# A change to a kernel

A Trainium2 kernel in Tile. Each change is traced through the code before it is run; then its result is given, and at the end why.

## The inputs

From the reference program:

~~~python
kernel_name = 'mk_prb_d2_jaxref_r8_9c1601'
~~~

The reference program's inputs, by name, type and shape:

~~~text
L0_attn_hidden_states: float32 [2, 1024, 256]
L0_attn_q_w: float32 [256, 256]
L0_attn_q_b: float32 [256]
L0_attn_k_w: float32 [256, 256]
L0_attn_k_b: float32 [256]
L0_attn_v_w: float32 [256, 256]
L0_attn_v_b: float32 [256]
L0_attn_o_w: float32 [256, 256]
L0_attn_o_b: float32 [256]
L0_ffn_W_up: float32 [1024, 256]
L0_ffn_W_gate: float32 [1024, 256]
L0_ffn_W_down: float32 [256, 1024]
L1_attn_q_w: float32 [256, 256]
L1_attn_k_w: float32 [256, 256]
L1_attn_v_w: float32 [256, 256]
L1_attn_q_b: float32 [256]
L1_attn_k_b: float32 [256]
L1_attn_v_b: float32 [256]
L1_attn_out_w: float32 [256, 256]
L1_attn_out_b: float32 [256]
L1_ffn_SU_ug: float32 [256]
L1_ffn_SU_dp: float32 [1024]
L1_ffn_Wscale_ug: float32 [2048]
L1_ffn_Wscale_dp: float32 [256]
L1_ffn_W_up: float32 [1024, 256]
L1_ffn_W_gate: float32 [1024, 256]
L1_ffn_W_down: float32 [256, 1024]
~~~

## The kernel

This version passes the check below. Lines that stand in the diff are not repeated here, as marked.

~~~python
from contextlib import ExitStack
import numpy as np
import concourse.bacc as bacc
import concourse.bass as bass
import concourse.tile as tile
from concourse import mybir
from concourse._compat import with_exitstack
from concourse.bass_utils import run_bass_kernel_spmd
from concourse.masks import make_identity
F32 = mybir.dt.float32
F32R = mybir.dt.float32r
AF = mybir.ActivationFunctionType
ALU = mybir.AluOpType
AX = mybir.AxisListType
PSUM = bass.MemoryType.PSUM
PE = mybir.EngineType.PE
P = 128
B, S, D = 2, 1024, 256
NH, HD = 16, 16
E = 1024
NB = E // P
C = 512
NC = B * S // C
CT = C // P
BT = S // P
F = 256
HS = 32
VW = HD + 1
NG = 4
HH = NH // 2
LN_EPS = 1e-5
# ... lines 32 to 38 stand in the diff
    nc = tc.nc
    x_d = a["x"].rearrange("(t p) d -> p t d", p=P)
    out_d = out.rearrange("(t p) d -> p t d", p=P)
    const = ctx.enter_context(tc.tile_pool(name="const", bufs=1))
    small = ctx.enter_context(tc.tile_pool(name="small", bufs=4))
    ps = ctx.enter_context(tc.tile_pool(name="ps", bufs=1, space=PSUM))
    def pair(name):
        return ps.tile([P, 2, C], F32, tag="pair", name=name, bufs=2)
    def bank(name):
        return ps.tile([P, C], F32, tag="bank", name=name, bufs=3)
# ... lines 49 to 97 stand in the diff
        hid = []
        for e in range(NB):
            cols = slice(e * P, (e + 1) * P)
            pug = bank("pug").rearrange("p (w n) -> p w n", w=2)
            for w, weight in enumerate((first, second)):
                for k in range(2):
                    nc.tensor.matmul(
                        pug[:, w, :],
                        lhsT=weight[:, k, cols],
                        rhs=xnT[c][:, k, at : at + F],
                        start=(k == 0),
                        stop=(k == 1),
                    )
                    if (w, k) != (1, 1):
                        yield F * COL
            act = const.tile([P, F], F32, tag="act", name="act", bufs=3)
            nc.scalar.activation(act, pug[:, 0, :], AF.Tanh, scale=half_scale(e))
            nc.vector.scalar_tensor_tensor(act, act, 1.0, pug[:, 0, :], ALU.add, ALU.mult)
            h = const.tile([P, F], F32, tag="hid", name="hid", bufs=18)
            nc.vector.scalar_tensor_tensor(h, pug[:, 1, :], scale(e), act, ALU.mult, ALU.mult)
            hid.append(h)
            yield F * COL
        for j in range(F // P):
            t = at // P + j
            cols = slice(j * P, (j + 1) * P)
            py = bank("py")[:, 0:D]
            for e in range(NB):
                nc.tensor.matmul(py, lhsT=hid[e][:, cols], rhs=down[:, e, :], start=(e == 0), stop=(e == NB - 1))
                if e < NB - 1:
                    yield D * COL
            nc.vector.tensor_add(xc[c][:, t, :], py, xc[c][:, t, :])
            yield D * COL
# ... lines 130 to 245 stand in the diff
        x = xnT[c][:, :, at0 : at0 + F]
        xs = at.tile([P, 2, 2, F], F32R, tag="stage", name="xs")
        nc.scalar.copy(xs[:, 0], x)
        nc.vector.tensor_tensor(xs[:, 1], x, xs[:, 0], ALU.subtract)
        hid = []
        for e in range(NB):
            cols = slice(e * P, (e + 1) * P)
            pug = bank("pug").rearrange("p (w n) -> p w n", w=2)
            for w, weight in enumerate((wu, wg)):
                mm(pug[:, w, :], [(weight[:, k, cols], xs[:, s, k, :]) for k in range(2) for s in range(2)])
                if w == 0:
                    yield 4 * F * PASS
            act = const.tile([P, F], F32, tag="act", name="act", bufs=3)
            nc.scalar.activation(act, pug[:, 0, :], AF.Tanh, scale=su_half)
            nc.vector.scalar_tensor_tensor(act, act, 1.0, pug[:, 0, :], ALU.add, ALU.mult)
            nc.vector.scalar_tensor_tensor(act, pug[:, 1, :], sgd, act, ALU.mult, ALU.mult)
            h = [const.tile([P, F], F32R, tag="hid", name="hid", bufs=18) for _ in range(2)]
            nc.scalar.copy(h[0], act)
            nc.gpsimd.tensor_tensor(h[1], act, h[0], ALU.subtract)
            hid.append(h)
            yield 4 * F * PASS
        for j in range(F // P):
            t = at0 // P + j
            cols = slice(j * P, (j + 1) * P)
            py = bank("py")[:, 0:D]
            for e in range(NB):
                for s in range(2):
                    nc.tensor.matmul(
                        py, lhsT=hid[e][s][:, cols], rhs=wd[:, e, :], start=(e + s == 0), stop=(e + s == NB)
                    )
                if e < NB - 1:
                    yield 2 * D * PASS
# ... lines 278 to 295 stand in the diff
            qh[b, g], ql[b, g], kk[b, g] = th[:, i, :], tl[:, i, :], tk[:, i, :]
            va[b, g] = tv[:, :, 4 * i : 4 * i + 4, :]
        half = HD // 2
        w3 = slice(gg * 3 * P, (gg + 1) * 3 * P)
        bias = qkvb[:, w3]
        def lay_out(i, rot, ks):
            cols = slice(i * P, (i + 1) * P)
            pt = bank("pt").rearrange("p (g n) -> p g n", g=4)
            for g in range(2):
                q4 = rot[:, 4 * g : 4 * g + 4, :, :].rearrange("p h s d -> p (h s d)")
                nc.tensor.transpose(pt[:, g, :], q4, ident)
                k4 = ks[:, 4 * g : 4 * g + 4, :, :].bitcast(F32).rearrange("p h s d -> p (h s d)")
                nc.tensor.transpose(pt[:, 2 + g, :], k4, ident)
            nc.scalar.copy(th[:, :, cols], pt[:, 0:2, :])
            nc.vector.tensor_tensor(tl[:, :, cols], pt[:, 0:2, :], th[:, :, cols], ALU.subtract)
            nc.scalar.copy(tk[:, :, cols], pt[:, 2:4, :])
        last = None
        for i in range(BT):
            c, j = divmod(b * BT + i, CT)
            pqkv = bank("pqkv")[:, 0 : 3 * P]
            for k in range(2):
                nc.tensor.matmul(
                    pqkv,
                    lhsT=xnT[c][:, k, j * P : (j + 1) * P],
                    rhs=wqkv[:, k, w3],
                    start=(k == 0),
                    stop=(k == 1),
                )
                if k == 0:
                    yield 3 * P * COL
            qk = at.tile([P, 2 * HH, 2, half], F32, tag="qk", name="qk")
            nc.vector.tensor_add(qk.rearrange("p h t f -> p (h t f)"), pqkv[:, 0 : 2 * P], bias[:, 0 : 2 * P])
            nc.vector.tensor_add(
                tv[:, i, :, 0:HD],
                pqkv[:, 2 * P :].rearrange("p (h d) -> p h d", d=HD),
                bias[:, 2 * P :].rearrange("p (h d) -> p h d", d=HD),
            )
            cos, sin = (
                trig[:, i, s, :].unsqueeze(1).unsqueeze(1).to_broadcast([P, 2 * HH, 2, half]) for s in range(2)
            )
            qs = at.tile([P, 2 * HH, 2, half], F32, tag="qs", name="qs", bufs=1)
            nc.gpsimd.tensor_tensor(qs, qk, sin, ALU.mult)
            nc.vector.tensor_tensor(qk, qk, cos, ALU.mult)
            rot = at.tile([P, 2 * HH, 2, HD], F32, tag="rot", name="rot")
            twice = [P, 2 * HH, 2, half]
            a0, a1, b0, b1 = (t[:, :, h, :].unsqueeze(2).to_broadcast(twice) for t in (qk, qs) for h in range(2))
            nc.vector.tensor_tensor(rot[:, :, :, 0:half], a0, b1, ALU.subtract)
            nc.gpsimd.tensor_tensor(rot[:, :, :, half:], a1, b0, ALU.add)
            ks = at.tile([P, HH, 2, HD], F32R, tag="ks", name="ks")
            nc.scalar.copy(ks[:, :, 0, :], rot[:, HH:, 0, :])
            nc.gpsimd.tensor_tensor(ks[:, :, 1, :], rot[:, HH:, 1, :], ks[:, :, 0, :], ALU.subtract)
            yield 3 * P * COL
            if last is not None:
                lay_out(*last)
                yield 4 * P * TR
            last = (i, rot, ks)
        lay_out(*last)
        yield 4 * P * TR
    hm = load(const, "hadamard", a["hadamard"], [P, P])
    hneg = const.tile([P, P], F32, tag="hneg", name="hneg")
    nc.vector.tensor_scalar_mul(hneg, hm, -1.0)
    su_ug = load(const, "su_ug", a["su_ug"], [P, 2])
    su_dp = load(const, "su_dp", a["su_dp"], [P, NB])
    ws_dp = load_row(const, "ws_dp", D)
    nc.vector.tensor_scalar_mul(ws_ug[:, 0:NB], ws_ug[:, 0:NB], 1.0 / 16.0)
    nc.vector.tensor_scalar_mul(ws_ug[:, NB:], ws_ug[:, NB:], 0.5 / 16.0)
    nc.vector.tensor_mul(ws_ug[:, 0:NB], ws_ug[:, 0:NB], ws_ug[:, NB:])
    nc.vector.tensor_scalar_mul(su_dp, su_dp, 1.0 / 32.0)
    had = {}
    def hadamard_in(name, tag):
        eff = const.tile([P, 2, E], F32, tag=tag, name=f"eff_{name}")
        view = a[name].rearrange("(k p) n -> p k n", p=P)
        for n in range(E // C):
            cols = slice(n * C, (n + 1) * C)
            raw = at.tile([P, 2, C], F32, tag="stage", name="raw")
            nc.sync.dma_start(out=raw, in_=view[:, :, cols])
            for m in range(2):
                pw = bank("pw")
                for k, h in enumerate((hm, hneg if m else hm)):
                    nc.tensor.matmul(pw, lhsT=h, rhs=raw[:, k, :], start=(k == 0), stop=(k == 1))
                    if k == 0:
                        yield C * COL
                nc.vector.tensor_scalar_mul(eff[:, m, cols], pw, su_ug[:, m : m + 1])
                yield C * COL
        had[name] = eff
    def hadamard_down():
        wd1 = const.tile([P, NB, D], F32, tag="wC", name="wd1")
        view = a["wdT1"].rearrange("(k p) n -> p k n", p=P)
        for n in range(NB // 2):
            raw = at.tile([P, 2, D], F32, tag="stage", name="raw")
            nc.sync.dma_start(out=raw, in_=view[:, 2 * n : 2 * n + 2, :])
            pw = bank("pw")
            mm(pw, [(hm, raw.rearrange("p k n -> p (k n)"))])
            nc.vector.tensor_copy(wd1[:, 2 * n : 2 * n + 2, :].rearrange("p k n -> p (k n)"), pw)
            yield C * COL
        other = const.tile([P, NB, D], F32, tag="wB", name="had_wd")
        src, dst = wd1, other
        for h in (1, 2, 4):
            s4 = src.rearrange("p (a two b) n -> p a two (b n)", two=2, b=h)
            d4 = dst.rearrange("p (a two b) n -> p a two (b n)", two=2, b=h)
            nc.gpsimd.tensor_tensor(d4[:, :, 0, :], s4[:, :, 0, :], s4[:, :, 1, :], ALU.add)
            nc.gpsimd.tensor_tensor(d4[:, :, 1, :], s4[:, :, 0, :], s4[:, :, 1, :], ALU.subtract)
            src, dst = dst, src
        for e in range(NB):
            nc.vector.scalar_tensor_tensor(wd1[:, e, :], src[:, e, :], su_dp[:, e : e + 1], ws_dp, ALU.mult, ALU.mult)
        had["wdT1"] = wd1
    def hadamards():
        yield from hadamard_down()
        yield from hadamard_in("wgT1", "wA")
        yield from hadamard_in("wuT1", "wB")
    parts_left = [C // F + 1] * NC
    def part_done(c):
        parts_left[c] -= 1
        if parts_left[c] == 0:
            nc.sync.dma_start(out=out_d[:, c * CT : (c + 1) * CT, :], in_=xc[c])
    def ffn1(cc):
        yield from ffn(
            cc,
            had["wgT1"],
            had["wuT1"],
            lambda e: ws_ug[:, NB + e : NB + e + 1],
            lambda e: ws_ug[:, e : e + 1],
            had["wdT1"],
        )
        part_done(cc * F // C)
    units = [(b, g) for b in range(B) for g in range(NG)]
    rows = [slice(h * HS, (h + 1) * HS) for h in range(4)]
    peaks = {}
    STEPS = 32
    due = []
    def later(slots, f):
        due.append([slots, f])
    def tick():
        for d in due:
            d[0] -= 1
        ready = [d for d in due if d[0] <= 0]
        due[:] = [d for d in due if d[0] > 0]
        for _, f in ready:
            f()
    def burst(scores):
        for s in range(max(len(passes) for _, passes in scores)):
            for sc, passes in scores:
                if s < len(passes):
                    nc.tensor.matmul(
                        sc, lhsT=passes[s][0], rhs=passes[s][1], start=(s == 0), stop=(s == len(passes) - 1)
                    )
    def scores_of(u, j, sc):
        b, g = units[u]
        qt, r = divmod(j, 4)
        kh, p = divmod(r, 2)
        qs, ks = slice(qt * P, (qt + 1) * P), slice(kh * C, (kh + 1) * C)
        return [
            (sc[:, i, :], [(q[b, g][rows[2 * p + i], qs], kk[b, g][rows[2 * p + i], ks]) for q in (qh, ql)])
            for i in range(2)
        ]
    def scores_max(u, j, sc):
        qt, r = divmod(j, 4)
        kh, p = divmod(r, 2)
        n, t = divmod(qt, CT)
        if (u, n) not in peaks:
            peaks[u, n] = small.tile([P, CT, 2, 4], F32, tag="peak", name="peak")
        peak = peaks[u, n]
        nc.vector.tensor_reduce(peak[:, t, kh, 2 * p : 2 * p + 2], sc, AX.X, ALU.max, negate=True)
        if j % 16 == 15:
            nm = small.tile([P, CT, 4], F32, tag="nm", name="nm")
            nc.vector.tensor_tensor(nm, peak[:, :, 0, :], peak[:, :, 1, :], ALU.min)
            nc.gpsimd.tensor_copy(tops[n][:, :, :, 0], nm)
            nc.gpsimd.tensor_tensor(tops[n][:, :, :, 1], nm, tops[n][:, :, :, 0], ALU.subtract)
# ... lines 464 to 475 stand in the diff
        n, r = divmod(i, 16)
        ks, qs = slice(r // 2 * P, (r // 2 + 1) * P), slice(n * C, (n + 1) * C)
        made = []
        for k in range(2):
            r = rows[2 * p + k]
            keys = kk[b, g][r, ks]
            made.append(
                (sc[:, k, :], [(keys, qh[b, g][r, qs]), (keys, ql[b, g][r, qs]), (ones_r[r, :], mx[u][r, qs])])
# ... lines 484 to 490 stand in the diff
    def weigh(u, n, kt, pr):
        b, g = units[u]
        for h in range(4):
            nc.tensor.matmul(
                po[h * HS : h * HS + VW, :],
                lhsT=va[b, g][:, kt, h, :],
                rhs=pr[h // 2][:, h % 2, :],
                start=(kt == 0),
# ... lines 499 to 505 stand in the diff
        b, g = units[u]
        pt = bank("pt")
        for j in range(CT):
            nc.tensor.transpose(pt[:, j * P : (j + 1) * P], oT[:, j * P : (j + 1) * P], ident)
        p4 = pt.rearrange("p (t h s) -> p t h s", t=CT, h=4)
# ... lines 511 to 517 stand in the diff
            rz.unsqueeze(3).to_broadcast([P, CT, 4, HD]),
# ... lines 519 to 524 stand in the diff
        aT = at.tile([P, 2, C], F32, tag="stage", name="aT")
        for k in range(2):
            pt = bank("pt")
            for j in range(CT):
                nc.tensor.transpose(pt[:, j * P : (j + 1) * P], att[b, n][:, j, k * P : (k + 1) * P], ident)
            nc.vector.tensor_copy(aT[:, k, :], pt)
            yield CT * P * TR
        for j in range(CT):
            py = bank("py")[:, 0:D]
            mm(py, [(aT[:, k, j * P : (j + 1) * P], wo1[:, k, :]) for k in range(2)])
            nc.vector.tensor_add(xc[c][:, j, :], py, xc[c][:, j, :])
# ... lines 536 to 596 stand in the diff
                    scm, sce = pair("scm"), pair("sce")
                    burst(scores_of(u + 1, i + p, scm) + weights_of(u, i, 1 - p, sce))
                    scores_max(u + 1, i + p, scm)
                    prs.append(weights_exp(sce))
                    if p == 0:
# ... lines 602 to 613 stand in the diff
            burst([x for p in range(2) for x in weights_of(u, i, p, scs[p])])
# ... lines 615 to 628 stand in the diff
        h = np.block([[h, h], [h, -h]])
    head = np.arange(P) // HD
    mask = np.concatenate([head[:, None] == head[None, :], head[:, None] == np.arange(8)[None, :]], axis=1)
    inv = np.float32(1.0) / np.float32(10000.0) ** (np.arange(0, HD, 2, dtype=np.float32) / np.float32(HD))
    freq = np.arange(S, dtype=np.float32)[:, None] * inv[None, :]
    trig = np.stack([np.cos(freq), np.sin(freq)], axis=1).astype(np.float32)
    return {
        "hadamard": h.astype(np.float32),
        "mask": mask.astype(np.float32),
        "trig": trig.reshape(BT, P, 2, HD // 2).transpose(1, 0, 2, 3),
    }
def _layout(i):
    def cols(v):
        return v.reshape(-1, P).T
    def halves(kind):
        return np.concatenate([i[f"L1_attn_{n}_{kind}"][g * P : (g + 1) * P] for g in range(2) for n in "qkv"])
    return {
        "x": i["L0_attn_hidden_states"].reshape(B * S, D),
        "wqT0": i["L0_attn_q_w"].T,
        "wkvT0": np.concatenate([i["L0_attn_k_w"], i["L0_attn_v_w"]]).T,
        "qb0": cols(i["L0_attn_q_b"]),
        "kvb0": np.concatenate([i["L0_attn_k_b"], i["L0_attn_v_b"]]),
        "woT0": i["L0_attn_o_w"].T,
        "ob0": i["L0_attn_o_b"],
        "wuT0": i["L0_ffn_W_up"].T,
        "wgT0": i["L0_ffn_W_gate"].T,
        "wdT0": i["L0_ffn_W_down"].T,
        "wqkvT1": halves("w").T,
        "qkvb1": halves("b"),
        "woT1": i["L1_attn_out_w"].T,
        "ob1": i["L1_attn_out_b"],
        "su_ug": cols(i["L1_ffn_SU_ug"]),
        "su_dp": cols(i["L1_ffn_SU_dp"]),
        "ws_ug": cols(i["L1_ffn_Wscale_ug"]),
        "ws_dp": i["L1_ffn_Wscale_dp"],
        "wuT1": i["L1_ffn_W_up"].T,
        "wgT1": i["L1_ffn_W_gate"].T,
        "wdT1": i["L1_ffn_W_down"].T,
    }
def kernel(**inputs):
    given = {k: np.asarray(v) for k, v in inputs.items()}
    arrays = {k: np.ascontiguousarray(v) for k, v in {**_layout(given), **_constants()}.items()}
    nc = bacc.Bacc("TRN2", target_bir_lowering=False, num_devices=1)
    aps, sent = {}, {}
    for name, v in arrays.items():
        sent[f"in_{name}"] = v
        aps[name] = nc.dram_tensor(f"in_{name}", v.shape, mybir.dt.from_np(v.dtype), kind="ExternalInput").ap()
    out = nc.dram_tensor("out", (B * S, D), F32, kind="ExternalOutput").ap()
    with tile.TileContext(nc) as tc:
        tile_two_layers(tc, aps, out)
    r = run_bass_kernel_spmd(nc, [sent], core_ids=[0])
    return r.results[0]["out"].reshape(B, S, D)
~~~

## The check

Each version is built for the chip and then run in the instruction-level simulator with its race detector on. The run must end, and the outputs must be finite and agree with the reference within bounds. A version can fail by a data race, a semaphore race, a deadlock, NaN or inf, wrong values, a read of memory that it has not written, or a refusal by the build. The simulator fills memory that was never written with NaN and refuses most reads of bytes that still belong to an earlier tile. Tile gives a tile its slot at its first write; tiles of one tag take their slots in the order in which the code first writes them, while other ready work may be reordered; a deadlock over slots is found when the kernel is built.

## Change 1, to the kernel above

~~~diff
--- before.py
+++ after.py
@@ -32,7 +32,7 @@
 Z_EPS = 1e-6
 T_EPS = 1e-8
 COL = 4 / 2400
-PASS = 1 / 2400
+PASS = 1.1 / 2400
 TR = 2 / 2400
 @with_exitstack
 def tile_two_layers(ctx: ExitStack, tc: tile.TileContext, a: dict, out: bass.AP):
@@ -49,49 +49,55 @@
     po = ps.tile([P, C], F32, tag="po", name="po")
     nc.vector.memset(po, 0.0)
     def load(pool, name, view, shape, tag=None):
-        t = pool.tile(list(shape), F32, tag=tag or name, name=name)
+        tag, bufs = tag or (name, 1)
+        t = pool.tile(list(shape), F32, tag=tag, name=name, bufs=bufs)
         nc.sync.dma_start(out=t, in_=view)
         return t
     def load_w(pool, name, k, n, tag=None):
         return load(pool, name, a[name].rearrange("(k p) n -> p k n", p=P), [P, k // P, n], tag)
     def load_row(pool, name, n):
         return load(pool, name, a[name].partition_broadcast(P), [P, n])
-    xc = []
+    xc, xnT = [], []
     for c in range(NC):
-        t = const.tile([P, CT, D], F32, tag=f"x{c}", name=f"x{c}")
-        nc.sync.dma_start(out=t, in_=x_d[:, c * CT : (c + 1) * CT, :])
-        xc.append(t)
-    xnT = [const.tile([P, 2, C], F32, tag=f"xnT{c}", name=f"xnT{c}") for c in range(NC)]
+        xc.append(const.tile([P, CT, D], F32, tag=f"x{c}", name=f"x{c}"))
+        xnT.append(const.tile([P, 2, C], F32, tag=f"xnT{c}", name=f"xnT{c}"))
+    def load_x(c):
+        nc.sync.dma_start(out=xc[c], in_=x_d[:, c * CT : (c + 1) * CT, :])
     ident = const.tile([P, P], F32, tag="ident", name="ident")
     make_identity(nc, ident)
-    eps = const.tile([P, 1], F32, tag="eps", name="eps")
-    nc.vector.memset(eps, LN_EPS)
     ones = const.tile([P, P], F32, tag="ones", name="ones")
     nc.vector.memset(ones, 1.0)
     ones_r = const.tile([P, P], F32R, tag="ones_r", name="ones_r")
     nc.vector.tensor_copy(ones_r, ones)
+    minus_half = const.tile([P, CT], F32, tag="minus_half", name="minus_half")
+    nc.vector.memset(minus_half, -0.5)
     def mm(out_, pairs):
         for i, (lhsT, rhs) in enumerate(pairs):
             nc.tensor.matmul(out_, lhsT=lhsT, rhs=rhs, start=(i == 0), stop=(i == len(pairs) - 1))
-    def norm_T(pool, src, dst):
+    def norm_T(src, dst):
         stats = small.tile([P, CT, 6], F32, tag="stats", name="stats")
         mv = small.tile([P, CT, 2], F32, tag="mv", name="mv")
         for j in range(CT):
             nc.vector.bn_stats(stats[:, j, :], src[:, j, :])
             nc.vector.bn_aggr(mv[:, j, :], stats[:, j, :])
         rstd = small.tile([P, CT], F32, tag="rstd", name="rstd")
-        nc.scalar.activation(rstd, mv[:, :, 1], AF.Sqrt, bias=eps)
-        nc.vector.reciprocal(rstd, rstd)
-        xn = pool.tile([P, CT, D], F32, tag="stage", name="xn")
+        nc.vector.tensor_scalar_add(rstd, mv[:, :, 1], LN_EPS)
+        nc.gpsimd.tensor_tensor(rstd, rstd, minus_half, ALU.pow)
+        shift = small.tile([P, CT], F32, tag="shift", name="shift")
+        nc.vector.scalar_tensor_tensor(shift, mv[:, :, 0], -1.0, rstd, ALU.mult, ALU.mult)
+        xn = at.tile([P, CT, D], F32, tag="stage", name="xn")
         for j in range(CT):
-            nc.vector.tensor_scalar(
-                xn[:, j, :], src[:, j, :], mv[:, j, 0:1], rstd[:, j : j + 1], ALU.subtract, ALU.mult
+            nc.scalar.activation(
+                xn[:, j, :], src[:, j, :], AF.Identity, bias=shift[:, j : j + 1], scale=rstd[:, j : j + 1]
             )
         for k in range(2):
             pt = bank("pt")
             for j in range(CT):
                 nc.tensor.transpose(pt[:, j * P : (j + 1) * P], xn[:, j, k * P : (k + 1) * P], ident)
-            nc.vector.tensor_copy(dst[:, k, :], pt)
+            if k == 0:
+                nc.scalar.copy(dst[:, k, :], pt)
+            else:
+                nc.vector.tensor_copy(dst[:, k, :], pt)
             yield CT * P * TR
     def ffn(cc, first, second, half_scale, scale, down):
         c, at = divmod(cc * F, C)
@@ -130,116 +136,162 @@
     def run(gen):
         for _ in gen:
             pass
+    def chain(*gens):
+        for g in gens:
+            yield from g
+    def take(gen, n):
+        for _ in range(n):
+            yield next(gen)
+    def weave(first, second, share):
+        owed = 0.0
+        for cost in first:
+            yield cost
+            owed += cost * share / (1 - share)
+            while owed > 0:
+                more = next(second, None)
+                if more is None:
+                    break
+                owed -= more
+                yield more
+        yield from second
+    at = ctx.enter_context(tc.tile_pool(name="at", bufs=2))
+    l0 = ExitStack()
+    w0 = l0.enter_context(tc.tile_pool(name="w0", bufs=1))
+    sb = l0.enter_context(tc.tile_pool(name="sa", bufs=1))
+    load_x(0)
+    wq = load_w(w0, "wqT0", D, D)
+    qb = load(w0, "qb0", a["qb0"], [P, 2])
+    load_x(1)
+    wkv = load_w(w0, "wkvT0", D, 2 * D)
+    kvb = load_row(w0, "kvb0", 2 * D)
+    load_x(2)
+    load_x(3)
+    mask = load(w0, "mask", a["mask"], [P, P + 8])
+    raw0, tern = {}, {}
+    for n, k, m, t, r in (
+        ("wuT0", D, E, "wA", "qh"),
+        ("wgT0", D, E, "wB", "ql"),
+        ("wdT0", E, D, "wC", "kk"),
+    ):
+        raw0[n] = load(at, n, a[n].rearrange("(k p) n -> p k n", p=P), [P, k // P, m], tag=(r, 1))
+        tern[n] = const.tile([P, k // P, m], F32R, tag=t, name=f"t_{n}")
+    wo = load_w(w0, "woT0", D, D)
+    ob = load_row(w0, "ob0", D)
     wqkv = load_w(const, "wqkvT1", D, 3 * D)
     qkvb = load_row(const, "qkvb1", 3 * D)
+    trig = load(const, "trig", a["trig"], [P, BT, 2, HD // 2])
     wo1 = load_w(const, "woT1", D, D)
     ob1 = load_row(const, "ob1", D)
-    trig = load(const, "trig", a["trig"], [P, BT, 2, HD // 2])
-    l0 = ExitStack()
-    w0 = l0.enter_context(tc.tile_pool(name="w0", bufs=1))
-    sb = l0.enter_context(tc.tile_pool(name="sa", bufs=2))
-    wq = load_w(w0, "wqT0", D, D)
-    wkv = load_w(w0, "wkvT0", D, 2 * D)
-    qb = load(w0, "qb0", a["qb0"], [P, 2])
-    kvb = load_row(w0, "kvb0", 2 * D)
-    mask = load(w0, "mask", a["mask"], [P, P + 8])
-    wo = load_w(w0, "woT0", D, D)
-    ob = load_row(w0, "ob0", D)
-    raw0, tern = {}, {}
-    for n, k, m, t in (("wuT0", D, E, "wA"), ("wgT0", D, E, "wB"), ("wdT0", E, D, "wC")):
-        raw0[n] = sb.tile([P, k // P, m], F32, tag="raw", name=n)
-        nc.sync.dma_start(out=raw0[n], in_=a[n].rearrange("(k p) n -> p k n", p=P))
-        tern[n] = const.tile([P, k // P, m], F32R, tag=t, name=f"t_{n}")
     ws_ug = load(const, "ws_ug", a["ws_ug"], [P, 2 * NB])
     su_half = const.tile([P, 1], F32, tag="su_half", name="su_half")
     sgd = const.tile([P, 1], F32, tag="sgd", name="sgd")
-    for c in range(NC):
-        run(norm_T(sb, xc[c], xnT[c]))
-    for b in range(B):
-        qT0 = []
-        kp = sb.tile([P, BT, D], F32, tag="kp", name="kp", bufs=1)
-        va0 = sb.tile([P, BT, 2, P + 8], F32, tag="va0", name="va0")
-        nc.gpsimd.memset(va0[:, :, :, P:], 1.0)
-        chunks = range(b * NC // B, (b + 1) * NC // B)
-        for c in chunks:
-            q = sb.tile([P, 2, C], F32, tag="q", name="q", bufs=3)
-            pq = pair("pq")
-            for m in range(2):
-                mm(pq[:, m, :], [(wq[:, k, m * P : (m + 1) * P], xnT[c][:, k, :]) for k in range(2)])
-                r = sb.tile([P, C], F32, tag="r", name="r")
-                nc.scalar.activation(r, pq[:, m, :], AF.Relu, bias=qb[:, m : m + 1])
-                t = sb.tile([P, C], F32, tag="t", name="t")
-                nc.vector.tensor_scalar(t, pq[:, m, :], qb[:, m : m + 1], 0.0, ALU.add, ALU.min)
-                nc.scalar.activation(t, t, AF.Exp)
-                nc.gpsimd.tensor_tensor(q[:, m, :], r, t, ALU.add)
-            qT0.append(q)
-            kc = sb.tile([P, CT, D], F32, tag="kc", name="kc")
-            i0 = c * CT - b * BT
-            for j in range(0, CT, 2):
-                pkv = pair("pkv")
-                for i in range(2):
-                    cols = slice((j + i) * P, (j + i + 1) * P)
-                    mm(pkv[:, i, :], [(xnT[c][:, k, cols], wkv[:, k, :]) for k in range(2)])
-                    nc.vector.tensor_add(kc[:, j + i, :], pkv[:, i, 0:D], kvb[:, 0:D])
-                    nc.vector.tensor_add(
-                        va0[:, i0 + j + i, :, 0:P],
-                        pkv[:, i, D:].rearrange("p (g d) -> p g d", g=2),
-                        kvb[:, D:].rearrange("p (g d) -> p g d", g=2),
-                    )
-            t = sb.tile([P, CT, D], F32, tag="kt", name="kt", bufs=1)
-            nc.vector.tensor_scalar_min(t, kc, 0.0)
-            nc.scalar.activation(t, t, AF.Exp)
-            nc.vector.scalar_tensor_tensor(kp[:, i0 : i0 + CT, :], kc, 0.0, t, ALU.max, ALU.add)
-        kv = sb.tile([P, 2, P + 8], F32, tag="kv", name="kv")
+    q0, kp0, va0, kv0 = {}, {}, {}, {}
+    def project0(c):
+        b, i0 = c // 2, c % 2 * CT
+        if i0 == 0:
+            kp0[b] = sb.tile([P, BT, D], F32, tag="kp", name="kp")
+            va0[b] = sb.tile([P, BT, 2, P + 8], F32, tag="va0", name="va0")
+            nc.gpsimd.memset(va0[b][:, :, :, P:], 1.0)
+        q0[c] = sb.tile([P, 2, C], F32, tag="q", name="q", bufs=2)
+        pq = pair("pq")
+        for m in range(2):
+            mm(pq[:, m, :], [(wq[:, k, m * P : (m + 1) * P], xnT[c][:, k, :]) for k in range(2)])
+            e = sb.tile([P, C], F32, tag="e", name="e", bufs=2)
+            nc.scalar.activation(e, pq[:, m, :], AF.Exp, bias=qb[:, m : m + 1])
+            r = sb.tile([P, C], F32, tag="r", name="r", bufs=2)
+            nc.scalar.activation(r, pq[:, m, :], AF.Relu, bias=qb[:, m : m + 1])
+            nc.vector.scalar_tensor_tensor(q0[c][:, m, :], e, 1.0, r, ALU.min, ALU.add)
+            yield 2 * C * COL
+        kc = sb.tile([P, CT, D], F32, tag="kc", name="kc")
+        for j in range(0, CT, 2):
+            pkv = pair("pkv")
+            for i in range(2):
+                cols = slice((j + i) * P, (j + i + 1) * P)
+                mm(pkv[:, i, :], [(xnT[c][:, k, cols], wkv[:, k, :]) for k in range(2)])
+                yield 4 * D * COL
+            nc.vector.tensor_add(
+                kc[:, j : j + 2, :], pkv[:, :, 0:D], kvb[:, 0:D].unsqueeze(1).to_broadcast([P, 2, D])
+            )
+            for i in range(2):
+                nc.scalar.copy(
+                    va0[b][:, i0 + j + i, :, 0:P], pkv[:, i, D:].rearrange("p (g d) -> p g d", g=2)
+                )
+        ke = sb.tile([P, CT, D], F32, tag="ke", name="ke")
+        nc.scalar.activation(ke, kc, AF.Exp)
+        nc.scalar.activation(kc, kc, AF.Relu)
+        nc.vector.scalar_tensor_tensor(kp0[b][:, i0 : i0 + CT, :], ke, 1.0, kc, ALU.min, ALU.add)
+    def state0(b):
+        kv0[b] = sb.tile([P, 2, P + 8], F32, tag="kv", name="kv")
         for g in range(2):
             pk = bank("pk")
-            mm(pk[:, 0 : P + 8], [(kp[:, i, g * P : (g + 1) * P], va0[:, i, g, :]) for i in range(BT)])
-            nc.vector.tensor_mul(kv[:, g, :], pk[:, 0 : P + 8], mask)
-        for ci, c in enumerate(chunks):
-            att = sb.tile([P, CT, D], F32, tag="att0", name="att0")
+            for i in range(BT):
+                nc.tensor.matmul(
+                    pk[:, 0 : P + 8],
+                    lhsT=kp0[b][:, i, g * P : (g + 1) * P],
+                    rhs=va0[b][:, i, g, :],
+                    start=(i == 0),
+                    stop=(i == BT - 1),
+                )
+                if i < BT - 1:
+                    yield (P + 8) * COL
+            kv = kv0[b][:, g, :]
+            vb = kvb[:, D + g * P : D + (g + 1) * P]
+            nc.vector.scalar_tensor_tensor(kv[:, 0:P], vb, pk[:, P : P + 1], pk[:, 0:P], ALU.mult, ALU.add)
+            nc.vector.tensor_mul(kv[:, 0:P], kv[:, 0:P], mask[:, 0:P])
+            nc.vector.tensor_mul(kv[:, P:], pk[:, P : P + 8], mask[:, P:])
+            yield (P + 8) * COL
+    def attend0(c):
+        kv = kv0[c // 2]
+        att0 = sb.tile([P, CT, D], F32, tag="att0", name="att0")
+        for j in range(0, CT, 2):
+            pa = pair("pa")
+            pav = pa[:, :, 0 : 2 * (P + 8)].rearrange("p j (g n) -> p j g n", g=2)
+            for i in range(2):
+                for g in range(2):
+                    mm(pav[:, i, g, :], [(q0[c][:, g, (j + i) * P : (j + i + 1) * P], kv[:, g, :])])
+            yield 4 * (P + 8) * COL
+            rz = small.tile([P, 2, 2, 8], F32, tag="rz", name="rz")
+            nc.vector.tensor_scalar_add(rz, pav[:, :, :, P:], Z_EPS)
+            nc.vector.reciprocal(rz, rz)
+            for i in range(2):
+                nc.vector.tensor_mul(
+                    att0[:, j + i, :].rearrange("p (g h d) -> p g h d", g=2, h=8),
+                    pav[:, i, :, 0:P].rearrange("p g (h d) -> p g h d", h=8),
+                    rz[:, i, :, :].unsqueeze(3).to_broadcast([P, 2, 8, HD]),
+                )
+        attT = sb.tile([P, 2, C], F32, tag="attT", name="attT")
+        pt = pair("pt0")
+        for k in range(2):
             for j in range(CT):
-                pa = bank("pa")
-                pav = pa[:, 0 : 2 * (P + 8)].rearrange("p (g n) -> p g n", g=2)
-                for g in range(2):
-                    mm(pav[:, g, :], [(qT0[ci][:, g, j * P : (j + 1) * P], kv[:, g, :])])
-                rz = small.tile([P, 2, 8], F32, tag="rz", name="rz")
-                nc.vector.tensor_scalar_add(rz, pav[:, :, P:], Z_EPS)
-                nc.vector.reciprocal(rz, rz)
-                nc.vector.tensor_mul(
-                    att[:, j, :].rearrange("p (g h d) -> p g h d", g=2, h=8),
-                    pav[:, :, 0:P].rearrange("p g (h d) -> p g h d", h=8),
-                    rz.unsqueeze(3).to_broadcast([P, 2, 8, HD]),
-                )
-            attT = sb.tile([P, 2, C], F32, tag="attT", name="attT", bufs=1)
-            pt = pair("pt0")
-            for k in range(2):
-                for j in range(CT):
-                    nc.tensor.transpose(pt[:, k, j * P : (j + 1) * P], att[:, j, k * P : (k + 1) * P], ident)
-                nc.scalar.copy(attT[:, k, :], pt[:, k, :])
-            nc.gpsimd.tensor_tensor(xc[c], xc[c], ob.unsqueeze(1).to_broadcast([P, CT, D]), ALU.add)
-            for j in range(CT):
-                py = bank("py")[:, 0:D]
-                mm(py, [(attT[:, k, j * P : (j + 1) * P], wo[:, k, :]) for k in range(2)])
-                nc.vector.tensor_add(xc[c][:, j, :], py, xc[c][:, j, :])
+                nc.tensor.transpose(pt[:, k, j * P : (j + 1) * P], att0[:, j, k * P : (k + 1) * P], ident)
+            yield CT * P * TR
+            nc.scalar.copy(attT[:, k, :], pt[:, k, :])
+        nc.gpsimd.tensor_tensor(xc[c], xc[c], ob.unsqueeze(1).to_broadcast([P, CT, D]), ALU.add)
+        for j in range(CT):
+            py = bank("py")[:, 0:D]
+            mm(py, [(attT[:, k, j * P : (j + 1) * P], wo[:, k, :]) for k in range(2)])
+            nc.vector.tensor_add(xc[c][:, j, :], py, xc[c][:, j, :])
+            yield 2 * D * COL
     scales = {}
-    for name, w in raw0.items():
+    def ternary(name):
+        w = raw0[name].rearrange("p k n -> p (k n)")
+        tv = tern[name].rearrange("p k n -> p (k n)")
         part = small.tile([P, 1], F32, tag="part", name="part")
-        nc.vector.tensor_reduce(part, w, AX.XY, ALU.add, apply_absolute_value=True)
+        nc.scalar.activation(tv, w, AF.Abs, accum_out=part)
         pt = bank("pt")
         mm(pt[:, 0:1], [(ones, part)])
-        sc = w0.tile([P, 3], F32, tag=f"sc_{name}", name=f"sc_{name}")
+        sc = const.tile([P, 3], F32, tag=f"sc_{name}", name=f"sc_{name}")
         nc.vector.tensor_scalar(sc[:, 0:1], pt[:, 0:1], 1.0 / (D * E), T_EPS, ALU.mult, ALU.add)
         nc.vector.tensor_scalar_mul(sc[:, 1:2], sc[:, 0:1], 0.5)
         nc.vector.tensor_scalar_mul(sc[:, 2:3], sc[:, 0:1], -0.5)
-        wv = w.rearrange("p k n -> p (k n)")
-        tv = tern[name].rearrange("p k n -> p (k n)")
-        nc.vector.tensor_scalar(tv, wv, sc[:, 1:2], None, ALU.is_gt)
-        nc.vector.scalar_tensor_tensor(tv, wv, sc[:, 2:3], tv, ALU.is_lt, ALU.subtract)
+        nc.vector.tensor_scalar(tv, w, sc[:, 1:2], None, ALU.is_gt)
+        nc.vector.scalar_tensor_tensor(tv, w, sc[:, 2:3], tv, ALU.is_lt, ALU.subtract)
         scales[name] = sc
-    nc.vector.tensor_copy(su_half, scales["wuT0"][:, 2:3])
-    nc.vector.tensor_mul(sgd, scales["wgT0"][:, 0:1], scales["wdT0"][:, 0:1])
-    nc.vector.tensor_mul(sgd, sgd, su_half)
-    l0.close()
+        if len(scales) == 3:
+            nc.vector.tensor_copy(su_half, scales["wuT0"][:, 2:3])
+            nc.vector.tensor_mul(sgd, scales["wgT0"][:, 0:1], scales["wdT0"][:, 0:1])
+            nc.vector.tensor_mul(sgd, sgd, su_half)
+        yield 0.1
     def ffn0(cc):
         c, at0 = divmod(cc * F, C)
         wu, wg, wd = (tern[n] for n in ("wuT0", "wgT0", "wdT0"))
@@ -278,18 +330,19 @@
             nc.vector.tensor_add(xc[c][:, t, :], py, xc[c][:, t, :])
             yield 2 * D * PASS
     def norm1(c):
-        yield from norm_T(at, xc[c], xnT[c])
+        yield from norm_T(xc[c], xnT[c])
         nc.gpsimd.tensor_tensor(xc[c], xc[c], ob1.unsqueeze(1).to_broadcast([P, CT, D]), ALU.add)
-    at = ctx.enter_context(tc.tile_pool(name="at", bufs=2))
     tops = []
     for n in range(2):
         t = at.tile([P, CT, 4, HS], F32R, tag=f"top{n}", name=f"top{n}", bufs=1)
         nc.vector.memset(t.bitcast(F32), 0.0)
         tops.append(t)
     qh, ql, kk, va, mx = {}, {}, {}, {}, {}
+    late = []
     def heads_of(b, gg):
-        th, tl, tk = (at.tile([P, 2, S], F32R, tag=n, name=n) for n in ("qh", "ql", "kk"))
-        tv = at.tile([P, BT, HH, VW], F32, tag="va", name="va")
+        pool = late[0] if gg else at
+        th, tl, tk = (pool.tile([P, 2, S], F32R, tag=n, name=n, bufs=1) for n in ("qh", "ql", "kk"))
+        tv = pool.tile([P, BT, HH, VW], F32, tag="va", name="va", bufs=1)
         nc.gpsimd.memset(tv[:, :, :, HD:], 1.0)
         for i in range(2):
             g = 2 * gg + i
@@ -464,12 +517,13 @@
             later(2, lambda: put_peaks(u, n))
     def put_peaks(u, n):
         if n == 0:
-            mx[u] = at.tile([P, S], F32R, tag="mx", name="mx")
+            mx[u] = late[0].tile([P, S], F32R, tag="mx", name="mx")
         pt = bank("pt")
         for t in range(CT):
             top = tops[n][:, t, :, :].bitcast(F32).rearrange("p h d -> p (h d)")
             nc.tensor.transpose(pt[:, t * P : (t + 1) * P], top, ident)
         nc.scalar.copy(mx[u][:, n * C : (n + 1) * C], pt)
+        left[0] -= CT * P * TR
         spent[0] += CT * P * TR
     def weights_of(u, i, p, sc):
         b, g = units[u]
@@ -484,7 +538,7 @@
             )
         return made
     def weights_exp(sc):
-        pr = at.tile([P, 2, C], F32, tag="pr", name="pr", bufs=4)
+        pr = late[0].tile([P, 2, C], F32, tag="pr", name="pr", bufs=4)
         nc.scalar.activation(pr, sc, AF.Exp, scale=HD**-0.5)
         return pr
     att = {}
@@ -499,7 +553,7 @@
                 stop=(kt == BT - 1),
             )
         if kt == BT - 1:
-            oT = at.tile([P, C], F32, tag="oT", name="oT", bufs=1)
+            oT = late[0].tile([P, C], F32, tag="oT", name="oT")
             nc.vector.tensor_copy(oT, po)
             later(1, lambda: normalise(u, n, oT))
     def normalise(u, n, oT):
@@ -511,7 +565,7 @@
         rz = small.tile([P, CT, 4], F32, tag="rz1", name="rz1")
         nc.vector.reciprocal(rz, p4[:, :, :, HD])
         if g == 0:
-            att[b, n] = at.tile([P, CT, D], F32, tag="att", name="att")
+            att[b, n] = late[0].tile([P, CT, D], F32, tag="att", name="att")
         nc.vector.tensor_mul(
             att[b, n][:, :, g * 4 * HD : (g + 1) * 4 * HD].rearrange("p t (h d) -> p t h d", h=4),
             p4[:, :, :, 0:HD],
@@ -519,6 +573,7 @@
         )
         if g == NG - 1:
             later(1, lambda: queue_next(project(b, n)))
+        left[0] -= CT * P * TR
         spent[0] += CT * P * TR
     def project(b, n):
         c = b * (NC // B) + n
@@ -536,61 +591,88 @@
             yield 2 * D * COL
         part_done(c)
     filler = []
-    spent = [0.0]
+    urgent = []
+    spent = [0.0, 0.0]
+    left = [0.0]
     def queue_next(gen):
         filler.insert(1, gen) if filler else filler.append(gen)
-    def fill(us):
-        spent[0] -= us
-        while spent[0] < 0 and filler:
+    def fill(us, queue, k=0):
+        spent[k] -= us
+        while spent[k] < 0 and queue:
             try:
-                spent[0] += next(filler[0])
+                cost = next(queue[0])
+                spent[k] += cost
+                left[0] -= cost
             except StopIteration:
-                filler.pop(0)
-        if not filler:
-            spent[0] = max(spent[0], 0.0)
-    def drain():
-        while filler:
-            fill(1e3)
+                queue.pop(0)
+        if not queue:
+            spent[k] = max(spent[k], 0.0)
+    def drain(queue):
+        while queue:
+            fill(1.0, queue)
+        spent[1] = 0.0
+    ffn0_cost = 32 * 4 * F * PASS + 2 * D * NB * 2 * PASS
+    ffn1_cost = 48 * F * COL
+    heads_cost = BT * (6 * P * COL + 4 * P * TR)
+    norm_cost = 2 * CT * P * TR
+    attention_cost = 2 * len(units) * norm_cost + NC * (norm_cost + CT * 2 * D * COL)
     with tc.manual_schedule(engines={PE}):
-        for cc in range(4):
-            run(ffn0(cc))
-            if cc % 2:
-                run(norm1(cc // 2))
-        run(heads_of(0, 0))
-        filler += [heads_of(0, 1)]
-        heads_next = filler[0]
+        run(chain(norm_T(xc[0], xnT[0]), norm_T(xc[1], xnT[1]), project0(0)))
+        first = heads_of(0, 0)
+        main = chain(
+            project0(1),
+            ternary("wuT0"),
+            state0(0),
+            ternary("wgT0"),
+            attend0(0),
+            ternary("wdT0"),
+            attend0(1),
+            ffn0(0),
+            ffn0(1),
+            norm1(0),
+            weave(chain(ffn0(2), ffn0(3)), take(first, 11), 0.2),
+            norm1(1),
+            first,
+        )
+        side = chain(
+            norm_T(xc[2], xnT[2]), norm_T(xc[3], xnT[3]), project0(2), project0(3), state0(1), attend0(2), attend0(3)
+        )
+        run(weave(main, side, 0.4))
+        l0.close()
+        late.append(ctx.enter_context(tc.tile_pool(name="late", bufs=2)))
         filler += [ffn0(4), ffn0(5), norm1(2), ffn0(6), ffn0(7), norm1(3)]
-        norm_last = filler[-1]
+        layer0_last = filler[-1]
         filler += [hadamards()] + [ffn1(cc) for cc in range(8)]
+        left[0] = (
+            4 * ffn0_cost + 2 * norm_cost + 12 * C * COL + 8 * ffn1_cost + 3 * heads_cost + attention_cost
+        )
         for j in range(0, STEPS, 2):
             scs = [pair("sc") for _ in range(2)]
             burst([x for i in range(2) for x in scores_of(0, j + i, scs[i])])
             for i in range(2):
                 scores_max(0, j + i, scs[i])
             tick()
-            fill(2.0)
-        while heads_next in filler:
-            fill(1.0)
+            fill(1.9, filler)
         slots = STEPS // 2
-        total = (
-            4 * (32 * 4 * F * PASS + 2 * D * NB * 2 * PASS)
-            + 2 * 2 * CT * P * TR
-            + 2 * BT * (6 * P * COL + 4 * P * TR)
-            + 12 * C * COL
-            + 8 * 48 * F * COL
-            + 2 * len(units) * (2 * CT * P * TR)
-            + NC * (2 * CT * P * TR + CT * 2 * D * COL)
-        )
-        share = total / (slots * (len(units) - 1) + slots / 2)
+        to_fill = [slots * (len(units) - 1) + slots / 2]
         pending = []
+        def slot(weight, must):
+            share = max(left[0], 0.0) / to_fill[0] * weight
+            to_fill[0] -= weight
+            tick()
+            if must:
+                fill(must, urgent, 1)
+            fill(max(share - must, 0.0), filler)
         def keep(u, i, prs):
             pending.append((u, i // 16, i % 16 // 2, prs))
         for u in range(len(units) - 1):
-            if u in (2, 4):
-                while norm_last in filler:
-                    fill(1.0)
-                queue_next(heads_of(1, u // 2 - 1))
-                heads_next = filler[1]
+            must = 0.0
+            if u in (0, 2, 4):
+                if u:
+                    while layer0_last in filler:
+                        fill(1.0, filler)
+                urgent.append(heads_of(*((0, 1), (1, 0), (1, 1))[u // 2]))
+                must = heads_cost / (slots - 1)
             for i in range(0, STEPS, 2):
                 prs = []
                 for p in range(2):
@@ -602,12 +684,9 @@
                         while pending:
                             weigh(*pending.pop(0))
                     else:
-                        tick()
-                        fill(share)
+                        slot(1, must)
                 keep(u, i, prs[::-1])
-            if u in (2, 4):
-                while heads_next in filler:
-                    fill(1.0)
+            drain(urgent)
         u = len(units) - 1
         for i in range(0, STEPS, 2):
             scs = [pair("sce") for _ in range(2)]
@@ -615,14 +694,13 @@
             prs = [weights_exp(sc) for sc in scs]
             while pending:
                 weigh(*pending.pop(0))
-            tick()
-            fill(share / 2)
+            slot(0.5, 0.0)
             keep(u, i, prs)
         while pending:
             weigh(*pending.pop(0))
         while due or filler:
             tick()
-            drain()
+            drain(filler)
 def _constants():
     h = np.ones((1, 1), np.float32)
     while len(h) < P:
~~~

### Trace

1. Hunks in order.
- PASS constant becomes 1.1/2400 (filler pricing only).
- `load` takes a (tag, bufs) pair; x loads move to `load_x`; `eps` goes and `minus_half` [P,CT] comes; `norm_T` uses GpSimd pow, a new `shift` tile and ScalarE Identity, with xn in `at` "stage".
- Layer 0 is split into generators `project0`, `state0`, `attend0`, `ternary`. Pool `sa` drops to bufs=1. The raw weights use `at` tags qh, ql, kk. `sc_*` moves to const.
- `heads_of`: th/tl/tk/tv have bufs=1, in `at` for gg=0 and in `late[0]` for gg=1.
- mx, pr, oT and att move to `late`; oT loses `bufs=1`.
- Scheduling: `weave`, `take`, `urgent`, `left`, `slot`; `l0.close()` moves after the woven run, and `late` opens with bufs=2.

2. `norm_T`. `tensor_scalar_add(rstd, mv[:, :, 1], LN_EPS)` then pow with -0.5 gives 1/sqrt(var+eps). The operands are SBUF and the engine is GpSimd, so no PSUM rule is touched; the Trainium skill does not say whether that engine has pow. `shift` = -mean*rstd, and Identity with scale=rstd, bias=shift gives (x-mean)*rstd. The removed `eps` has no other reader. `minus_half` is memset before any norm.

3. Layer-0 algebra. q = min(exp(x),1)+relu(x): for x>0 this is 1+x, otherwise exp(x), as before. The V bias is no longer in va0; `scalar_tensor_tensor(kv[:, 0:P], vb, pk[:, P : P + 1], pk[:, 0:P], ALU.mult, ALU.add)` adds vb times the sum of k', since column P of va0 is ones. That matches. The operand check: one PSUM tensor plus a PSUM pointer scalar, and the Trainium skill's PSUM page limits VectorE to one PSUM tensor input without counting pointer scalars. Legal.

4. Does `attend0` lose sums with two groups per bank? `mm(pav[:, i, g, :], [one pair])`: each group is a single matmul with start and stop, on disjoint columns 0..135 and 136..271. Clearing bits does not clear data, so g=0 survives g=1.

5. Can the weave deadlock on single slots? Costs: a project0 step is 1.707, a state0 step 0.227, a norm step 0.427; owed grows by 2/3 of the main cost.
- First main step (1.707) owes 1.138: side emits norm_T(2) twice and norm_T(3) once. Second main step: the last norm step and project0(2) m=0. So `memset(va0[1])` and q0[2] are traced before project0(1) is finished.
- va0[1] needs va0[0] released, that is, all 16 matmuls of state0(0). q0[2] needs q0[0], read by attend0(0).
- On PE, project0(2) m=0 and m=1 fill one pair. ScalarE empties it into e and r (two slots each), so the pair frees although the q0[2] write waits.
- pkv(2, j=0) is issued around ternary("wuT0"), and its copies into va0[1] wait for state0(0). pkv(2, j=2) i=0 falls near state0's twelfth step. That makes two pairs held, while state0 uses a bank, so PE proceeds and va0[0] is freed.
- attend0(0): pa j=0 takes the pair of pkv(2, j=0), pa j=2 reuses it, and i=1 of the held pkv follows. q0[0] is then free and e, r are released.
- project0(3) m=0 lands at about attend0(0)'s second py step, after that. state0(1), which needs the kv slot, comes after attend0(1). No cycle here.

6. Bank tag, three slots. In the inner weave ffn0(2) may hold pug and heads_of pqkv, while the side by then is in attend0(3) (side position about 33 of 38), whose py is evacuated before its yield. That is three at most. In attention: filler one, urgent one, and a transient transpose one. Fits.

7. `take(first, 11)`: heads_of yields 2, then 3 per i; eleven yields end at i=3, so only c=0, normed by norm1(0). i=4 follows norm1(1). The order holds. qh, ql and kk wait for the raw weights, whose last readers are the ternary calls that come earlier.

8. Replacement of heads. heads_of(1,0) starts in u=2's first slot, after `weigh(*pending.pop(0))` of unit 1 at p==0; `drain(urgent)` ends it before u=3 reads unit 4. heads_of(1,1) at u=4 likewise follows unit 3's last weigh, and unit 6 is read first at u=5.

9. Space: does `late` fit where w0 and sa were? Bytes per partition, rounded to 32.
- const: x 16384, xnT 16384, ident/ones/ones_r 1536, minus_half 32, wA..wC 24576, wqkv 6144, qkvb 3072, trig 512, wo1 2048, ob1 1024, ws_ug 64, su_half+sgd 64, sc 96, act 3072, hid 18432, hadamard+hneg 1024, su_ug+su_dp 64, ws_dp 1024. Sum 95552.
- small (four each): stats 96, mv 32, rstd 32, shift 32, rz 128, part 32, peak 128, nm 64, rz1 64 = 608, so 2432.
- at: stage 8192, qh/ql/kk 24576, va 4352, tops 4096, qk 2048, qs 1024, rot 4096, ks 2048. Sum 50432.
- late: qh/ql/kk 24576, va 4352, mx 8192, pr 16384, oT 2×2048=4096, att 8192. Sum 65792.
- Total 214208. The skill's SBUF page gives 224 KiB active less 16 KiB of descriptor scratch, about 208 KiB = 212992. The total is 1216 bytes over.

10. Cross-check with the passing version. const is 95456 there (no sc, eps for minus_half); small is 2048 (no shift, rz 64); at is 49152+8704+8192+4096+9216+mx 8192+pr 16384+oT 2048+att 8192 = 114176. Total 211680, which fits with 1312 to spare. The change adds 96+384+2048 = 2528, mostly oT's second slot. During layer 0, w0 is 11840 and sa 50752, so that phase totals 211008 and fits; only `late` overflows.

11. Weighing. The arithmetic, weave order, banks and head lifetimes all close. The space sum does not: const, small and at stay open while `late` reserves 65792 bytes and 64576 remain. This would be met at build, on every schedule. The doubt is whether usable space is exactly 208 KiB, which the page gives as approximate. The forecast is a refusal for lack of SBUF space.

Verdict before the run: the build refuses it (chance of passing: 27 in 100).

### Result

The version was refused by the build.

~~~text
ValueError: Not enough space for pool "late" with 64.25 kb per partition, max_allocated=0 in MemoryType.SB. There was 62.90625 kb per partition left
  Pool allocated at kernel.py:642
  line 756, in kernel: tile_two_layers(tc, aps, out)
~~~

## Trying a fix

Step 9 found this fault: its 65792 bytes are the message's 64.25 kb for pool "late", while 62.90625 kb is 64416 bytes, so 1376 are missing. The lost `bufs=1` on `oT` set it off. One slot saves 2048 bytes and keeps both pools and the new schedule.

~~~diff
--- before.py
+++ after.py
@@ -554,5 +554,5 @@
             )
         if kt == BT - 1:
-            oT = late[0].tile([P, C], F32, tag="oT", name="oT")
+            oT = late[0].tile([P, C], F32, tag="oT", name="oT", bufs=1)
             nc.vector.tensor_copy(oT, po)
             later(1, lambda: normalise(u, n, oT))
~~~

Pool `late` now needs 63744 bytes against 64416, which leaves 672. A new `oT` is written only once per eight key tiles, and `later(1, ...)` puts the transposes of the previous one well before that, so one slot closes no cycle. The remaining risk is a fault that the refusal hid: a slot deadlock in the layer-0 weave, or the GpSimd `ALU.pow`. The counts in the trace speak against the deadlock. Chance of passing: 75 in 100.

The patched version produced NaN or inf.

~~~text
NonfiniteError: dt.float32@pq_223_set:[[1024, 128], [1, 512]]_acted has 128 nonfinite elements, 0.1953125%
~~~

### A second try, on top of the first

The space fault is gone: the pool fits, and a fault that the refusal hid now shows. The message names a view of `pq`, 128 partitions by 512 elements, with 128 nonfinite elements after the activation. The change replaced the clamp `nc.vector.tensor_scalar(t, pq[:, m, :], qb[:, m : m + 1], 0.0, ALU.add, ALU.min)` before `AF.Exp` with `ALU.min` after it. `AF.Exp` now sees positive arguments, and fp32 overflows above about 88.7, so the later `min` comes too late. Step 3 compared the two forms without that range. Overflow is the likely reading, since the values behind `pq` are not printed. `nc.scalar.activation(ke, kc, AF.Exp)` has the same slip. The clamp has to come before both exponentials.

~~~diff
--- before.py
+++ after.py
@@ -198,5 +198,6 @@
             mm(pq[:, m, :], [(wq[:, k, m * P : (m + 1) * P], xnT[c][:, k, :]) for k in range(2)])
             e = sb.tile([P, C], F32, tag="e", name="e", bufs=2)
-            nc.scalar.activation(e, pq[:, m, :], AF.Exp, bias=qb[:, m : m + 1])
+            nc.vector.tensor_scalar(e, pq[:, m, :], qb[:, m : m + 1], 0.0, ALU.add, ALU.min)
+            nc.scalar.activation(e, e, AF.Exp)
             r = sb.tile([P, C], F32, tag="r", name="r", bufs=2)
             nc.scalar.activation(r, pq[:, m, :], AF.Relu, bias=qb[:, m : m + 1])
@@ -218,5 +219,6 @@
                 )
         ke = sb.tile([P, CT, D], F32, tag="ke", name="ke")
-        nc.scalar.activation(ke, kc, AF.Exp)
+        nc.vector.tensor_scalar_min(ke, kc, 0.0)
+        nc.scalar.activation(ke, ke, AF.Exp)
         nc.scalar.activation(kc, kc, AF.Relu)
         nc.vector.scalar_tensor_tensor(kp0[b][:, i0 : i0 + CT, :], ke, 1.0, kc, ALU.min, ALU.add)
~~~

Every argument of both exponentials is now at most zero, so each result lies between 0 and 1, and the later `min` with 1.0 changes nothing. No tile is added, and `e` and `ke` keep their slots and their order of first writes, so the space total stands. If `pq` itself were nonfinite, a nonfinite value would be reported again. A later fault in the woven schedule remains possible. Chance of passing: 77 in 100.

The patched version passed the check.

The run confirms that the version is built, meets no nonfinite value and agrees with the reference; the patched version was not run on a chip. The patch cures both faults: the second slot is no longer requested, and neither exponential can overflow. It gives up the direct `AF.Exp` read of `pq` and puts a VectorE clamp back before each exponential. The `ke` clamp was not tested alone, so it is not proven necessary.

## Why change 1 failed

A pool's full reservation must fit beside the pools open at that moment, and a tile without its own `bufs` takes its pool's default. The passing kernel also put `oT` in a pool with `bufs=2`, but wrote `bufs=1` on the tile.

The second rule is that an activation's result must be finite, not only the output. For a large positive argument the exponential overflows to infinity. `ALU.min` with 1.0 would turn that into 1, so the algebra of step 3 gives the right sum, but the check refuses the infinity before it is clamped. Two lines protected the passing kernel: the `ALU.add, ALU.min` clamp on `t`, and `nc.vector.tensor_scalar_min(t, kc, 0.0)`, each before its `AF.Exp`. The patched version passes with clamps in both places, which bears out the overflow reading.

On a chip. The build refuses this version, so no program exists and nothing reaches a chip.

The trace in hindsight. The forecast of a refusal for space was right, and step 9 decided it. The trace did not foresee the second fault: step 3 compared final values and left out the size of the intermediate.

False is step 9's "1216 bytes over": the message gives 1376. Likewise step 11's "64576 remain" is 64416, and step 10's "1312 to spare" is 1152 under the same limit. All three rest on 212992 usable bytes; the open pools' 148416 plus 64416 make 212832. The printed lines do not show where the other 160 bytes go.

Step 1's "filler pricing only" leaves out the weave, where `PASS` prices the `ffn0` steps that raise `owed`.

Step 11's doubt is settled as far as `late` needs it: the message gives the space left. The pass of the patched version agrees with what steps 5 to 8 conclude, no deadlock and no early replacement of heads, and with step 2 on GpSimd's pow; it does not confirm each count in them.

To carry over. When tiles move to a new pool and one loses its own `bufs`, multiply its bytes by the pool's default and add up every pool open at that moment. Where the limit is known only approximately, a small spare proves little. When a clamp moves from before an exponential to after it, check the range of the intermediate too: equal final values do not show that it stays finite.
